# A change to a kernel

A Trainium2 kernel in raw Bass. Each change is traced through the code before it is run; then its result is given, and at the end why.

## The inputs

From the reference program:

~~~python
kernel_name = 'mk_adaln_attn_ffn_d1_seqx_r8_47c608'
~~~

The reference program's inputs, by name, type and shape:

~~~text
x: float32 [64, 32, 512]
itok_Bx16_0_63: int32 [64, 16]
itok_B_207_1644: int32 [64]
itok_B_0_30: int32 [64]
L0_cond_Wq: float32 [4096, 512]
L0_cond_Wk: float32 [1024, 512]
L0_cond_Wv: float32 [1024, 512]
L0_cond_Wo: float32 [512, 4096]
L0_cond_q_norm_w: float32 [128]
L0_cond_k_norm_w: float32 [128]
L0_cond_k_cache: float32 [64, 32, 8, 128]
L0_cond_v_cache: float32 [64, 32, 8, 128]
L0_attn_w_qkv: float32 [6144, 512]
L0_attn_w_dense: float32 [512, 4096]
L0_cond2_weights: float32 [32, 32, 32]
L0_ffn_W_base: float32 [512, 512]
L0_ffn_b_base: float32 [512]
L0_ffn_W_gate: float32 [8, 512]
L0_ffn_A: float32 [8, 16, 512]
L0_ffn_B: float32 [8, 512, 16]
~~~

## The kernel

This version passes the check below. Parts that the changes do not touch are left out, as marked.

~~~python
import math
from contextlib import ExitStack
import numpy as np
import concourse.bass as bass
from concourse import mybir
F32 = mybir.dt.float32
F32R = mybir.dt.float32r
BF16 = mybir.dt.bfloat16
I32 = mybir.dt.int32
ACT = mybir.ActivationFunctionType
ALU = mybir.AluOpType
AX = mybir.AxisListType
B, S, HID = 64, 32, 512
TOK = B * S
P = 128
D, HQ, HK = 128, 32, 8
G = HQ // HK
PAGES, PSIZE, NPP = 64, 32, 16
L = PSIZE * NPP
KC = HID // P
TILES = TOK // P
# ... lines 22 to 25 left out
E, R = 8, 16
ER = E * R
# ... lines 28 to 31 left out
HALF = D // 2
GS = G * S
def split_product(pe, out, a_hi, a_lo, b_hi, b_lo, start, stop):
    pe.matmul(out, a_hi, b_hi, start=start, stop=False)
    pe.matmul(out, a_hi, b_lo, start=False, stop=False)
    return pe.matmul(out, a_lo, b_hi, start=False, stop=stop)
def cached_loads(nc, c, scratch):
# ... lines 39 to 44 left out
    def gather_k(pool, b, slot):
        for half in range(2):
            first = half * NPP // 2
            page = nc.values_load_multi_w_load_instructions(
                c["table"][0:1, bass.ds(b * NPP + first, NPP // 2)], engines=(mybir.EngineType.Pool,), min_val=0, max_val=PAGES - 1,
                skip_runtime_bounds_check_because="the reference's indices lie in the pool")[1]
            for k in range(NPP // 2):
                m = pool.tensor_copy(k_slots[slot][:, first + k, :], k_pool[:, bass.ds(page[k], 1), :].rearrange("p o n -> p (o n)"))
        m.then_inc(c["k_gathered"], 1)
    c.update(load_q=load_q, load_k_own=load_k_own, gather_k=gather_k)
def stage1(nc, c, a, scratch):
    UN = TILES // 2
# ... lines 57 to 60 left out
    with ExitStack() as opened:
        hold = opened.enter_context
# ... lines 63 to 84 left out
        w_loaded = hold(nc.semaphore("w_loaded"))
# ... lines 86 to 103 left out
        ident_step = hold(nc.semaphore("ident_step"))
# ... lines 105 to 127 left out
        def _(sp):
# ... lines 129 to 139 left out
            for s in range(SEQ):
                r = slice(s * S, (s + 1) * S)
# ... lines 142 to 148 left out
            def load_pool(part, piece, pieces):
                size = quarter // pieces
                first = part * quarter + piece * size
                cols = slice(first, first + size)
                sp.dma_start(k_pool[:, cols], a["kpool"][:, cols]).then_inc(c["pool_loaded"], 16)
# ... lines 154 to 200 left out
        def _(pool):
            pool.memset(c["ident"][:, :], 0.0).then_inc(ident_step, 1)
            for s in range(SEQ):
                pool.wait_ge(ident_step, s + 1)
                pool.iota(c["tok_i"][s * S:(s + 1) * S, :], pattern=[[0, 1]], base=0, channel_multiplier=1).then_inc(ident_step, 1)
            pool.wait_ge(ident_step, SEQ + 1)
            pool.iota(key_i[:, :], pattern=[[1, L]], base=0, channel_multiplier=0).then_inc(ident_step, 1)
            pool.wait_ge(ident_step, SEQ + 2)
            pool.affine_select(out=c["ident"][:, :], in_=c["ident"][:, :], compare_op=ALU.not_equal, fill=1.0,
                               base=0, pattern=[[-1, P]], channel_multiplier=1).then_inc(ident_step, 1)
# ... lines 211 to 225 left out
        def _(act):
            act.sem_inc(turned_done, 2)
            act.sem_inc(squared, 1)
            def x_high(span):
                toks = slice(span * SPAN, (span + 1) * SPAN)
                act.wait_ge(x_loaded[span % 2], 16 * (span // 2 + 1))
                act.activation(x_hi[:, :, toks], x_raw[:, span % 2, :, :], ACT.Copy).then_inc(x_hi_done, 1)
            def split(slot, load, q):
                part = slice(q * 512, (q + 1) * 512)
                if q == 0:
                    act.wait_ge(w_loaded, load * 16 + 16)
                act.activation(w_hi[slot][:, part], w_raw[:, part], ACT.Copy).then_inc(w_hi_done, 1)
# ... lines 238 to 250 left out
            def turn_copy(r, half, u):
                act.wait_ge(turn_done, r + 3)
                act.wait_ge(store_free[u % 2], half * 16 + 16)
                for t in range(2):
                    src = ps_turn[:, u % 2, t, :].rearrange("p (g b s) -> p g b s", g=G, b=SEQ)
                    dst = turned[:, u % 2, t * 512:(t + 1) * 512].rearrange("p (b g s) -> p g b s", g=G, b=SEQ)
                    m = act.activation(dst, src, ACT.Copy)
                m.then_inc(turned_done, 1)
            def v_copy(n, u, stores):
                act.wait_ge(proj_done, n + 1)
                act.wait_ge(store_free[u % 2], stores * 16 + 16)
                for t in range(2):
                    m = act.activation(turned[:, u % 2, t * 512:(t + 1) * 512], ps_proj[:, u % 2, t, :], ACT.Copy)
# ... lines 264 to 305 left out
        def _(dve):
# ... lines 307 to 311 left out
            def x_low(span):
                toks = slice(span * SPAN, (span + 1) * SPAN)
                dve.wait_ge(x_hi_done, span + 1)
                dve.tensor_tensor(x_lo[:, :, toks], x_raw[:, span % 2, :, :], x_hi[:, :, toks].bitcast(F32), ALU.subtract).then_inc(x_lo_done, 1)
            def split(blk, slot, q):
                part = slice(q * 512, (q + 1) * 512)
                dve.wait_ge(w_hi_done, blk * KC + q + 1)
                m = dve.tensor_tensor(w_lo[slot][:, part], w_raw[:, part], w_hi[slot][:, part].bitcast(F32), ALU.subtract)
# ... lines 320 to 336 left out
            step(dve.tensor_scalar(turns, turns, magic, None, ALU.subtract))
# ... lines 338 to 357 left out
            for tab, row in ((tab_q, wq_row), (tab_k, wk_row)):
                for half in range(2):
                    cols = slice(half * HALF, (half + 1) * HALF)
                    other = slice((1 - half) * HALF, (2 - half) * HALF)
                    def w(part):
                        return row[:, part].rearrange("p (o f) -> p o f", o=1).to_broadcast([P, TILES, HALF])
                    step(dve.tensor_tensor(tab[:, 0, :, cols], cos_t, w(cols), ALU.mult))
                    step(dve.tensor_tensor(tab[:, 1, :, cols], sin_t, w(other), ALU.mult))
# ... lines 366 to 386 left out
            def rotate(r, u, tab, norms):
                tiles = slice(2 * u, 2 * u + 2)
# ... lines 389 to 394 left out
                for half in range(2):
                    cols = slice(half * HALF, (half + 1) * HALF)
                    other = slice((1 - half) * HALF, (2 - half) * HALF)
                    m = dve.tensor_tensor(sin4[:, :, :, cols], rows4[:, :, :, other],
                                          tab[:, 1, tiles, cols].rearrange("p t (o d) -> p t o d", o=1).to_broadcast([P, 2, G, HALF]), ALU.mult)
# ... lines 400 to 444 left out
        def _(pe):
            def project(n, blk, slot, u):
# ... lines 447 to 457 left out
                for t in range(2):
                    cols = slice((2 * u + t) * P, (2 * u + t + 1) * P)
                    for k in range(KC):
                        w = slice(k * 512, (k + 1) * 512)
                        m = split_product(pe, ps_proj[:, u % 2, t, :], x_hi[:, k, cols], x_lo[:, k, cols],
# ... lines 463 to 492 left out
def stage2(nc, hold, c, a, scratch):
    with ExitStack() as opened:
        place = opened.enter_context
# ... lines 496 to 530 left out
        def sync(sp):
            def load_v_pages(b, slot, half):
                first = half * NPP // 2
                page = nc.values_load_multi_w_load_instructions(
                    c["table"][0:1, bass.ds(b * NPP + first, NPP // 2)], engines=(mybir.EngineType.SP,), min_val=0, max_val=PAGES - 1,
                    skip_runtime_bounds_check_because="the reference's indices lie in the pool")[1]
                for k in range(NPP // 2):
                    sp.dma_start(v_all[:, slot, first + k, :], a["vpool"][bass.ds(page[k], 1)].rearrange("o p n -> p (o n)")
# ... lines 539 to 542 left out
            def pair_of(i, first, last):
                for j in range(2):
                    b = i * 2 + j
                    if not (first and j == 0) and not (last and j == 1):
# ... lines 547 to 553 left out
        def gpsimd(pool):
# ... lines 555 to 569 left out
            def four_of(i, first, last):
                for j in range(SEQ):
                    b = i * SEQ + j
                    begun = not (first and j == 0)
                    if not (last and j >= 2):
# ... lines 575 to 578 left out
                    if begun and not (last and j == SEQ - 1):
# ... lines 580 to 592 left out
        def scalar(act, heads):
# ... lines 594 to 600 left out
            def normalise(n, k):
                act.wait_ge(inv_done, n + 1)
                act.activation(probs[:, k % BUF, :], probs[:, k % BUF, :], ACT.Copy, scale=inv[:, k % BUF:k % BUF + 1]).then_inc(w_done, 1)
            def copy_o(grp, slot, stores):
# ... lines 605 to 607 left out
                act.activation(o_t[:, slot, :, :], ps_o[:, :, 0:GS], ACT.Copy).then_inc(o_copied, 1)
            def pair_of(i, first, last):
                for k in range(2 * HK):
                    n, g = i * 2 * HK + k, k // G
                    exps(n, k)
                    if k % G == G - 1 and not (first and g < 2):
                        copy_o(i * 4 + g - 2, g % 2, i * 2 + g // 2 - 1)
                    if not (first and k == 0):
# ... lines 616 to 621 left out
            for g in range(G):
                heads["first_w_high"](act, g)
            copy_o(GROUPS - 2, 0, B - 1)
            for k in range(2):
                heads["h_high"](act, 0, k)
            copy_o(GROUPS - 1, 1, B - 1)
        def vector(dve):
# ... lines 629 to 649 left out
            def pair_of(i, first, last):
                for k in range(2 * HK):
                    n, g = i * 2 * HK + k, k // G
                    if k % HK == 2 and not (last and k > HK):
                        reach_of(i * 2 + k // HK + 1, 1 - k // HK)
                    lowest(n, k, i * 2 + k // HK)
                    if not (first and k == 0):
                        inverse(n - 1, k - 1)
                    if not (first and k < 2):
# ... lines 659 to 666 left out
        def tensor(pe):
            def scores(n, k, b):
# ... lines 669 to 675 left out
                for pages, cols in ((slice(0, SPLIT), slice(LOW, 512)), (slice(SPLIT, NPP + 1), slice(512, LOW + KEYS))):
                    for q in range(SEQ):
                        head = e * SEQ + q
                        m = pe.matmul(ps_scores[q * S:(q + 1) * S, k % 2, cols], q_slots[j][:, head, r * S:(r + 1) * S],
                                      k_slots[j][:, pages, head * PSIZE:(head + 1) * PSIZE], start=True, stop=True)
                m.then_inc(scores_done, 1)
            def values(grp, g, loads, pages):
                e, j = g % 2, g // 2
                if pages[0] == 0:
                    if e == 0:
                        pe.wait_ge(v_loaded[j], loads * 16 * NPP + 16 * NPP)
                        pe.wait_ge(v_own_loaded[j], loads * 16 + 16)
                    pe.wait_ge(turned_w, grp * G + G)
                    pe.wait_ge(o_copied, grp + 1)
                for t in pages:
                    for q in range(SEQ):
                        rows = slice(q * S, (q + 1) * S)
# ... lines 693 to 697 left out
            def pair_of(i, first):
                for k in range(0, 2 * HK, 2):
# ... lines 700 to 702 left out
                    if not (first and g < 2):
# ... lines 704 to 711 left out
def over_heads(nc, hold, name, tiles, w_in, heads, result, tokens_first, copies, h_free, bank_ready, seam=False, ready=None, loads=None,
               cached=None, high_parts=None, low_parts=None):
    w_raw, w_hi, w_lo, h_raw, h_hi, h_lo, ps = (tiles[k] for k in ("w_raw", "w_hi", "w_lo", "h_raw", "h_hi", "h_lo", "ps"))
    w_loaded = [hold(nc.semaphore(f"{name}_w_loaded{k}")) for k in range(2)]
# ... lines 716 to 719 left out
    h_lo_done = hold(nc.semaphore(f"{name}_h_lo_done"))
    unit_done = hold(nc.semaphore(f"{name}_unit_done"))
    bank_free = hold(nc.semaphore(f"{name}_bank_free"))
    UN = 2 * NT
    LAST = HK // 2 - 1
    def load_w(sp, grp, slot):
        sp.dma_start(w_raw[slot][:, :, :], w_in[bass.ds(grp, 1)].rearrange("o p (g n) -> p (o g) n", g=G)).then_inc(w_loaded[slot], 16)
    def load_h(sp, grp, span, slot):
        if cached and isinstance(grp, int) and grp == 0:
            for k in range(2):
                sp.wait_ge(cached["o_store_free"][k], 16 * BS * (span + 1))
        sp.dma_start(h_raw[slot][:, :, :], heads[span * BS:(span + 1) * BS, :, bass.ds(grp, 1), :]
                     .rearrange("b p o n -> p b (o n)")).then_inc(h_loaded[slot], 16)
    def sync(sp):
        if not seam:
            sp.wait_ge(cached["k_gathered"], B)
            load_w(sp, 0, 0)
# ... lines 737 to 753 stand in the diff
    def first_w_high(act, g):
        if g == 0:
            act.wait_ge(w_loaded[0], 16)
        m = act.activation(w_hi[0][:, g, :], w_raw[0][:, g, :], ACT.Copy)
        if g == G - 1:
            m.then_inc(w_hi_done, 1)
    def h_high(act, i, k):
        n = i * UN + k
        act.wait_ge(h_loaded[k % 2], i * (UN * 8) + (k // 2) * 16 + 16)
        if not isinstance(n, int) or n >= 2:
            act.wait_ge(unit_done, n - 1)
        else:
            act.wait_ge(*h_free[n])
        act.activation(h_hi[k % 2][:, :, :].rearrange("p g (b s) -> p b g s", s=S),
                       h_raw[k % 2][:, :, :].rearrange("p b (g s) -> p b g s", s=S), ACT.Copy).then_inc(h_hi_done, 1)
    def scalar(act):
        def split_w(slot, load):
            act.wait_ge(w_loaded[slot], load * 16 + 16)
            act.activation(w_hi[slot][:, :, :], w_raw[slot][:, :, :], ACT.Copy).then_inc(w_hi_done, 1)
        def groups(i, first, last):
            if high_parts and last:
                high_parts(act)
            for k in range(2 if first else 0, UN):
                h_high(act, i, k)
                if k % NT == 2 and not (last and k > NT):
# ... lines 779 to 783 left out
    def w_low(dve, grp, slot):
        dve.wait_ge(w_hi_done, grp + 1)
        dve.tensor_tensor(w_lo[slot][:, :, :], w_raw[slot][:, :, :], w_hi[slot][:, :, :].bitcast(F32), ALU.subtract).then_inc(w_lo_done, 1)
    def h_low(dve, n, slot):
        dve.wait_ge(h_hi_done, n + 1)
        dve.tensor_tensor(h_lo[slot][:, :, :].rearrange("p g (b s) -> p b g s", s=S),
                          h_raw[slot][:, :, :].rearrange("p b (g s) -> p b g s", s=S),
                          h_hi[slot][:, :, :].bitcast(F32).rearrange("p g (b s) -> p b g s", s=S),
                          ALU.subtract).then_inc(h_lo_done, 1)
# ... lines 793 to 796 left out
    def vector(dve):
        if not seam:
            first_low(dve)
        def groups(i, last):
            for k in range(UN):
                n = i * UN + k
                if not (last and k == UN - 1):
                    h_low(dve, n + 1, (k + 1) % 2)
                if k % NT == 2 and not (last and k > NT):
# ... lines 806 to 816 left out
                if low_parts and last and k == 0:
# ... lines 818 to 822 left out
    def unit(pe, i, k, parts=range(4)):
        n = i * UN + k
        w, s = k // NT, k % 2
        if parts[0] == 0:
            if k % NT == 0:
                pe.wait_ge(w_lo_done, i * 2 + k // NT + 1)
            pe.wait_ge(h_lo_done, n + 1)
            pe.wait_ge(bank_free, n + 1)
        for j in parts:
            if isinstance(n, int) and (n, j) in bank_ready:
                pe.wait_ge(*bank_ready[n, j])
            cols = slice(j * P, (j + 1) * P)
            for g in range(G):
                if tokens_first:
                    m = split_product(pe, ps[s][j], h_hi[s][:, g, cols], h_lo[s][:, g, cols],
                                      w_hi[w][:, g, :], w_lo[w][:, g, :], g == 0, g == G - 1)
                else:
                    m = split_product(pe, ps[s][j], w_hi[w][:, g, cols], w_lo[w][:, g, cols],
# ... lines 841 to 843 left out
    def tensor(pe):
        for k in range(1 if seam else 0, UN):
# ... lines 846 to 849 left out
    return dict(sync=sync, scalar=scalar, vector=vector, tensor=tensor, load_w=load_w, load_h=load_h, first_w_high=first_w_high,
                h_high=h_high, first_low=first_low, unit=unit, h_lo_done=h_lo_done)
def values_of_y(nc, a, scratch, y, y_hi, y_lo, first_w):
    with ExitStack() as opened:
        hold = opened.enter_context
        BANKS = 6
        w_raw = hold(nc.sbuf_tensor("yv_w_raw", [P, KC, HK * D], F32))
# ... lines 857 to 860 left out
        w_loaded = [hold(nc.semaphore(f"yv_w_loaded{k}")) for k in range(2)]
        w_hi_done = hold(nc.semaphore("yv_w_hi_done"))
        w_lo_done = hold(nc.semaphore("yv_w_lo_done"))
        y_hi_done = hold(nc.semaphore("yv_y_hi_done"))
        y_lo_done = hold(nc.semaphore("yv_y_lo_done"))
# ... lines 866 to 871 left out
        def _(sp):
            for half in range(2):
                cols = slice(half * 512, (half + 1) * 512)
                sp.dma_start(w_raw[:, :, cols], a["wv2"].rearrange("p (k n) -> p k n", k=KC)[:, :, cols]).then_inc(w_loaded[half], 16)
# ... lines 876 to 883 left out
        def _(act):
            def y_high(span):
                toks = slice(span * SPAN, (span + 1) * SPAN)
                act.activation(y_hi[:, :, toks], y[:, :, toks], ACT.Copy).then_inc(y_hi_done, 1)
            y_high(0)
            for half in range(2):
                cols = slice(half * 512, (half + 1) * 512)
                act.wait_ge(w_loaded[half], 16)
                act.activation(w_hi[:, :, cols], w_raw[:, :, cols], ACT.Copy).then_inc(w_hi_done, 1)
            for t in range(TILES):
                if t % 4 == 0 and t // 4 + 1 < NT:
                    y_high(t // 4 + 1)
# ... lines 896 to 898 left out
                act.activation(rows[:, t % 3, 0:512], ps_v[:, t * 2 % BANKS, :], ACT.Copy).then_inc(by_act, 1)
        @block.vector
        def _(dve):
            def y_low(span):
                toks = slice(span * SPAN, (span + 1) * SPAN)
                dve.wait_ge(y_hi_done, span + 1)
                dve.tensor_tensor(y_lo[:, :, toks], y[:, :, toks], y_hi[:, :, toks].bitcast(F32), ALU.subtract).then_inc(y_lo_done, 1)
            y_low(0)
            for half in range(2):
                cols = slice(half * 512, (half + 1) * 512)
                dve.wait_ge(w_hi_done, half + 1)
                dve.tensor_tensor(w_lo[:, :, cols], w_raw[:, :, cols], w_hi[:, :, cols].bitcast(F32), ALU.subtract).then_inc(w_lo_done, 1)
            for t in range(TILES):
                if t % 4 == 0 and t // 4 + 1 < NT:
                    y_low(t // 4 + 1)
# ... lines 914 to 918 left out
        def _(pe):
            for t in range(TILES):
                toks = slice(t * P, (t + 1) * P)
                if t % 4 == 0:
                    pe.wait_ge(y_lo_done, t // 4 + 1)
                for half in range(2):
                    cols = slice(half * 512, (half + 1) * 512)
# ... lines 926 to 929 left out
                    for k in range(KC):
                        m = split_product(pe, ps_v[:, (t * 2 + half) % BANKS, :], y_hi[:, k, toks], y_lo[:, k, toks],
                                          w_hi[:, k, cols], w_lo[:, k, cols], k == 0, k == KC - 1)
                    m.then_inc(v_done, 1)
def stage4(nc, hold, c, a, scratch, y_hi, y_lo, w_raw, w_loaded):
    with ExitStack() as opened:
        place = opened.enter_context
# ... lines 937 to 964 left out
        UN = 2 * NT
        PJ = 5
        STEPS = 8
        LAST = HK // 2 - 1
        def sync(sp, heads):
# ... lines 970 to 972 left out
                src = scratch["v"][k % NT * SPAN:(k % NT + 1) * SPAN, bass.ds(grp * D, D)]
                sp.dma_start(v_r[:, k % 2, :, :], src.rearrange("(j p) d -> p j d", p=P)).then_inc(v_loaded[k % 2], 16)
            load_v(0, 0)
            load_v(0, 1)
            heads["load_w"](sp, 0, 0)
            def groups(i, last):
                for k in range(UN):
                    n = i * UN + k
                    if k % NT == 0 and not (last and k > 0):
                        sp.wait_ge(w_lo_done, i * 2 + k // NT + 1)
                        sp.dma_start(w_raw[:, :, :].rearrange("p k n -> p (k n)"),
                                     a["w2"][bass.ds(i * 2 + k // NT + 1, 1)].rearrange("o p n -> p (o n)")).then_inc(w_loaded, 16)
# ... lines 985 to 990 stand in the diff
                    dst = scratch["aT"][k % NT * BS:(k % NT + 1) * BS, :, bass.ds(i * 2 + k // NT, 1), :]
                    sp.dma_start(dst.rearrange("b p o n -> p b (o n)"), o_t[:, k % 2, :, :]).then_inc(store_free[k % 2], 16)
                    if last and NT <= k < NT + 2:
                        sp.wait_ge(w_lo_done, HK)
                        sp.wait_ge(store_free[k % 2], 32)
                        heads["load_h"](sp, 0, k - NT, k - NT)
            with sp.Fori(0, LAST) as i:
                groups(i, False)
            groups(LAST, True)
            for k in range(2):
                sp.wait_ge(store_free[k], 16 + 16 * HK * NT // 2)
        def scalar(act, heads):
            act.sem_inc(o_free, 1)
            act.sem_inc(proj_free, 2)
            def split_w(grp, slot):
                act.wait_ge(w_loaded, grp * 16 + 16)
                act.activation(w_hi[:, slot, :, :], w_raw[:, :, :], ACT.Copy).then_inc(w_hi_done, 1)
            def copies(n, k, parts):
                for r in parts:
                    act.wait_ge(proj_done, n * PJ + r + 1)
                    src = ps_proj[:, (k * PJ + r) % 2, :]
                    if r < G:
                        m = act.activation(q_t[:, k % 2, :, r, :], src.rearrange("p (b s) -> p b s", s=S), ACT.Copy)
                    else:
                        m = act.activation(k_t[:, k % 2, :], src, ACT.Copy)
                    m.then_inc(proj_free, 1)
            split_w(0, 0)
            copies(0, 0, range(PJ))
            def groups(i, last):
                for k in range(UN):
                    n = i * UN + k
                    if not (last and k == UN - 1):
                        copies(n + 1, k + 1, range(1))
                    act.wait_ge(soft_step, n * STEPS + 4)
                    act.activation(probs[:, :, :], scores[:, :, :], ACT.Exp, scale=SCALE).then_inc(exp_done, 1)
                    if k % NT == 1 and not (last and k > NT):
                        split_w(i * 2 + k // NT + 1, 1 - k // NT)
                    if last and k == NT:
                        for g in range(G):
# ... lines 1030 to 1037 stand in the diff
                        m = act.activation(o_t[:, k % 2, q:BS:SEQ, :], ps_o[:, q, :, :], ACT.Copy)
                    m.then_inc(o_free, 1)
            with act.Fori(0, LAST) as i:
                groups(i, False)
            groups(LAST, True)
        def vector(dve, heads):
            def split_w(grp, slot):
                dve.wait_ge(w_hi_done, grp + 1)
                dve.tensor_tensor(w_lo[:, slot, :, :], w_raw[:, :, :], w_hi[:, slot, :, :].bitcast(F32),
                                  ALU.subtract).then_inc(w_lo_done, 1)
            split_w(0, 0)
            def over_keys(col):
                return col.rearrange("p (b o) -> p b o", o=1).to_broadcast([P, BS, S])
            def groups(i, last):
                for k in range(UN):
                    n = i * UN + k
                    base = n * STEPS
# ... lines 1055 to 1058 left out
                    dve.wait_ge(soft_step, base + 1)
                    dve.tensor_tensor(scores[:, :, :], scores[:, :, :], causal, ALU.add).then_inc(soft_step, 1)
                    dve.wait_ge(soft_step, base + 2)
                    dve.tensor_reduce(top[:, :], scores[:, :, :], AX.X, ALU.max).then_inc(soft_step, 1)
                    dve.wait_ge(soft_step, base + 3)
                    dve.tensor_tensor(scores[:, :, :], scores[:, :, :], over_keys(top[:, :]), ALU.subtract).then_inc(soft_step, 1)
                    dve.wait_ge(exp_done, n + 1)
                    dve.tensor_reduce(total[:, :], probs[:, :, :], AX.X, ALU.add).then_inc(soft_step, 1)
                    dve.wait_ge(soft_step, base + 5)
                    dve.reciprocal(inv[:, :], total[:, :]).then_inc(soft_step, 1)
                    dve.wait_ge(soft_step, base + 6)
                    dve.tensor_tensor(weights[:, :].rearrange("p (b s) -> p b s", s=S), probs[:, :, :], over_keys(inv[:, :]),
                                      ALU.mult).then_inc(soft_step, 1)
                    dve.wait_ge(soft_step, base + 7)
                    dve.transpose(weights_t[:, :, :].rearrange("p r n -> p (r n)"), weights[:, :]).then_inc(soft_step, 1)
                    if k % NT == 1 and not (last and k > NT):
                        split_w(i * 2 + k // NT + 1, 1 - k // NT)
                    if last and k == UN - 2:
                        heads["first_low"](dve)
# ... lines 1078 to 1080 left out
        def tensor(pe, heads):
            def project(n, k, grp, parts):
# ... lines 1083 to 1085 left out
                for r in parts:
                    pe.wait_ge(proj_free, n * PJ + r + 1)
                    for q in range(KC):
                        cols = slice(r * D, (r + 1) * D)
                        toks = slice(span * SPAN, (span + 1) * SPAN)
                        m = split_product(pe, ps_proj[:, (k * PJ + r) % 2, :], w_hi[:, w, q, cols], w_lo[:, w, q, cols],
# ... lines 1092 to 1105 left out
            def groups(i, last):
                for k in range(UN):
                    n = i * UN + k
                    s = k % 2
                    more = not (last and k == UN - 1)
                    if more:
                        project(n + 1, k + 1, i * 2 + (k + 1) // NT, range(PJ))
                    else:
                        heads["unit"](pe, 0, 0, range(3))
# ... lines 1115 to 1117 left out
                    for j in range(4):
                        for q in range(SEQ):
                            rows = slice(q * S, (q + 1) * S)
                            m = pe.matmul(ps_o[:, q, j, :], v_r[rows, s, j, :], weights_t[rows, j, :], start=True, stop=True)
                    m.then_inc(pv_done, 1)
                    if more:
                        score(n + 1, 1 - s)
                    else:
                        heads["unit"](pe, 0, 0, range(3, 4))
            for i in range(LAST):
                groups(i, False)
            groups(LAST, True)
    return dict(sync=sync, scalar=scalar, vector=vector, tensor=tensor, proj_done=proj_done, soft_step=soft_step, o_free=o_free,
                units=HK * NT, projections=PJ, steps=STEPS)
def stage6(nc, c, a, x2, mixed, f, out):
    with ExitStack() as opened:
        hold = opened.enter_context
# ... lines 1135 to 1142 stand in the diff
        hw = hold(nc.sbuf_tensor("s6_hw", [P, TILES, ER], F32))
        hw_hi = hold(nc.sbuf_tensor("s6_hw_hi", [P, 2, P], F32R))
        hw_lo = hold(nc.sbuf_tensor("s6_hw_lo", [P, 2, P], F32R))
        done = hold(nc.sbuf_tensor("s6_done", [P, 2, HID], F32))
        ps_y = hold(nc.psum_tensor("s6_ps_y", [P, 4, 512], F32))
        ps_g = hold(nc.psum_tensor("s6_ps_g", [P, 2, 512], F32))
# ... lines 1149 to 1154 stand in the diff
        g_copied = hold(nc.semaphore("s6_g_copied"))
        exp_in = hold(nc.semaphore("s6_exp_in"))
        exp_out = hold(nc.semaphore("s6_exp_out"))
        hw_done = hold(nc.semaphore("s6_hw_done"))
        t_done = hold(nc.semaphore("s6_t_done"))
        hw_hi_done = hold(nc.semaphore("s6_hw_hi_done"))
        hw_lo_done = hold(nc.semaphore("s6_hw_lo_done"))
        out_done = hold(nc.semaphore("s6_out_done"))
        biased = hold(nc.semaphore("s6_biased"))
        added = hold(nc.semaphore("s6_added"))
        stored = [hold(nc.semaphore(f"s6_stored{k}")) for k in range(2)]
        block = hold(nc.Block())
        QUART = TILES // 4
        @block.sync
        def _(sp):
            for t in range(TILES):
                sp.wait_ge(added, t + 1)
                sp.dma_start(out[t * P:(t + 1) * P, :], done[:, t % 2, :]).then_inc(stored[t % 2], 16)
            for k in range(2):
                sp.wait_ge(stored[k], 16 * TILES // 2)
        @block.scalar
        def _(act):
# ... lines 1177 to 1182 stand in the diff
                act.wait_ge(t_done, t + 1)
                act.activation(hw_hi[:, t % 2, :], ps_t[:, t % 2, 0:P], ACT.Copy).then_inc(hw_hi_done, 1)
        @block.vector
        def _(dve):
            steps = [0]
            def step(m):
                steps[0] += 1
                m.then_inc(step_done, 1)
                dve.wait_ge(step_done, steps[0])
            def copy_g(t):
                dve.wait_ge(g_done, t + 1)
                dve.tensor_copy(gate_h[:, t, :], ps_g[:, t % 2, 0:E + ER]).then_inc(g_copied, 1)
            for t in range(TILES):
                dve.wait_ge(y_hi_done, t + 1)
                dve.tensor_tensor(y_low[:, t, :], ps_y[:, t % 4, :], y_high[:, t, :].bitcast(F32), ALU.subtract).then_inc(y_lo_done, 1)
                if t >= 2:
                    copy_g(t - 2)
            for t in (TILES - 2, TILES - 1):
                copy_g(t)
            dve.wait_ge(g_copied, TILES)
            dve.wait_ge(order_set, 1)
            logits = gate_h[:, :, 0:E]
            def wide(col):
                return col[:, :].rearrange("p (t o) -> p t o", o=1).to_broadcast([P, TILES, E])
            step(dve.tensor_copy(order[:, :], order_i[:, :]))
            rank = order[:, :].rearrange("p (o e) -> p o e", o=1).to_broadcast([P, TILES, E])
            for k in range(2):
                src = logits if k == 0 else pick[3][:, :, :]
                step(dve.tensor_reduce(best[k][:, :], src, AX.X, ALU.max))
                step(dve.tensor_tensor(pick[k][:, :, :], src, wide(best[k]), ALU.is_equal))
                step(dve.tensor_tensor(pick[k][:, :, :], pick[k][:, :, :], rank, ALU.mult))
# ... lines 1214 to 1218 left out
            step(dve.tensor_tensor(best[2][:, :], best[1][:, :], best[0][:, :], ALU.subtract))
# ... lines 1220 to 1227 left out
            def low_of(t):
                dve.wait_ge(hw_hi_done, t + 1)
                dve.tensor_tensor(hw_lo[:, t % 2, :], ps_t[:, t % 2, 0:P], hw_hi[:, t % 2, :].bitcast(F32), ALU.subtract).then_inc(hw_lo_done, 1)
            for part in range(4):
                tiles = slice(part * QUART, (part + 1) * QUART)
                dve.tensor_tensor(hw[:, tiles, :].rearrange("p t (e r) -> p (t e) r", r=R),
                                  gate_h[:, tiles, E:].rearrange("p t (e r) -> p t e r", r=R),
                                  pick[2][:, tiles, :].rearrange("p t (e o) -> p t e o", o=1).to_broadcast([P, QUART, E, R]),
                                  ALU.mult).then_inc(hw_done, 1)
                if part < 2:
                    low_of(part)
            dve.wait_ge(loaded, 64)
            def bias_of(t):
                dve.tensor_tensor(x2[:, t, :], x2[:, t, :], bias[:, :], ALU.add).then_inc(biased, 1)
# ... lines 1242 to 1271 stand in the diff
                if t >= 2:
                    gate(t - 2)
            for t in (TILES - 2, TILES - 1):
                gate(t)
            def base(t):
                if t >= 4:
                    pe.wait_ge(added, t - 3)
                for k in range(KC):
                    cols = slice(k * P, (k + 1) * P)
                    split_product(pe, ps_y[:, t % 4, :], y_high[:, t, cols], y_low[:, t, cols], wb[1][:, k, :], wb[2][:, k, :], k == 0, False)
            def turn(t):
                pe.wait_ge(hw_done, t // QUART + 1)
# ... lines 1284 to 1301 stand in the diff
        ident = hold(nc.sbuf_tensor("ident", [P, P], F32))
        tok_i = hold(nc.sbuf_tensor("tok_i", [P, 1], I32))
        tok_f = hold(nc.sbuf_tensor("tok_f", [P, 1], F32))
        subj = hold(nc.sbuf_tensor("subj", [P, TILES], I32))
        table = hold(nc.sbuf_tensor("table", [1, B * NPP], I32))
        causal = hold(nc.sbuf_tensor("causal", [P, S], F32))
        own_seq = hold(nc.sbuf_tensor("own_seq", [P, SEQ], F32))
        c = dict(ident=ident, tok_i=tok_i, tok_f=tok_f, subj=subj, table=table, causal=causal, own_seq=own_seq)
        with ExitStack() as parts:
            keep = parts.enter_context
            c.update(k_pool=keep(nc.sbuf_tensor("k_pool", [P, PAGES * HK * PSIZE], F32)),
                     pool_loaded=keep(nc.semaphore("pool_loaded")),
# ... lines 1314 to 1319 left out
            with ExitStack() as early:
                first = early.enter_context
                c["early_tiles"] = dict(
                    w_raw=first(nc.sbuf_tensor("w_raw", [P, KC * 512], F32)),
                    w_hi0=first(nc.sbuf_tensor("w_hi0", [P, KC * 512], F32R)), w_lo0=first(nc.sbuf_tensor("w_lo0", [P, KC * 512], F32R)),
                    turning=first(nc.sbuf_tensor("turning", [P, 2, 1024], F32)),
                    by_cos=first(nc.sbuf_tensor("by_cos", [P, 1024], F32)), by_sin=first(nc.sbuf_tensor("by_sin", [P, 1024], F32)),
                    squares=first(nc.sbuf_tensor("squares", [P, 8, D], BF16)))
# ... lines 1328 to 1333 left out
        def head_tile(place, name, k):
            return place(nc.sbuf_tensor(f"{name}{k}", [P, G, HID], F32 if "raw" in name else F32R))
# ... lines 1336 to 1339 left out
        with ExitStack() as parts:
            y_hi = parts.enter_context(nc.sbuf_tensor("y_hi", [P, KC, TOK], F32R))
            y_lo = parts.enter_context(nc.sbuf_tensor("y_lo", [P, KC, TOK], F32R))
        with ExitStack() as parts:
# ... lines 1344 to 1351 left out
                if beside:
                    place(nc.sbuf_tensor(f"s5_beside_{name}{k}", [P, beside], F32))
            x2 = place(nc.sbuf_tensor("x2", [P, TILES, HID], F32))
            for name in ("w_raw", "w_hi", "w_lo", "h_hi"):
                place5(name, 1)
            for name in ("w_raw", "w_hi", "w_lo", "h_raw"):
                place5(name, 0)
            place5("h_raw", 1, 512)
            place5("h_hi", 0, 512 + KC * 5 * D)
            place5("h_lo", 0, 512)
            place5("h_lo", 1, 512)
            mix = place(nc.sbuf_tensor("s6_mix", [P, TILES, S], F32))
# ... lines 1364 to 1370 stand in the diff
        mix_loaded = hold(nc.semaphore("s6_mix_loaded"))
        with ExitStack() as parts:
# ... lines 1373 to 1378 stand in the diff
        with ExitStack() as parts:
            place = parts.enter_context
            pairs = [[head_tile(place, f"s3_h_{part}", k) for part in ("hi", "lo")] for k in range(2)]
            s3_tiles.update(h_hi=[pair[0] for pair in pairs], h_lo=[pair[1] for pair in pairs])
            s3_ps = place(nc.psum_tensor("s3_ps", [P, 2, 4, 512], F32))
            s3_tiles["ps"] = [[s3_ps[:, k, j, :] for j in range(4)] for k in range(2)]
        over3 = over_heads(nc, hold, "s3", s3_tiles, a["wo"], scratch["oT"],
                           lambda span, j: y[:, j, span * SPAN:(span + 1) * SPAN], tokens_first=False, copies=True, cached=cached,
                           h_free=[(cached["shift_done"], B * HK), (cached["pv_done"], 2 * B - 2)],
                           bank_ready={(0, 0): (cached["shift_done"], B * HK), (1, 0): (cached["o_copied"], 2 * B + 1)})
        with nc.Block() as block:
            @block.sync
# ... lines 1391 to 1405 left out
            def _(pe):
                cached["tensor"](pe)
                over3["tensor"](pe)
        with ExitStack() as parts:
            w_raw = parts.enter_context(nc.sbuf_tensor("s4_w_raw", [P, KC, 5 * D], F32))
            w_loaded = hold(nc.semaphore("s4_w_loaded"))
            values_of_y(nc, a, scratch, y, y_hi, y_lo, (w_raw, w_loaded))
            seam = stage4(nc, hold, c, a, scratch, y_hi, y_lo, w_raw, w_loaded)
        last = seam["units"] * seam["projections"]
        with ExitStack() as parts:
            place = parts.enter_context
            s5_ps = [place(nc.psum_tensor(f"s5_ps{k}", [P, n, 512], F32)) for k, n in enumerate((3, 4, 1))]
# ... lines 1418 to 1424 stand in the diff
        def residual_and_mixes(pool):
            pool.wait_ge(seam["proj_done"], last)
            for span in range(NT):
                pool.dma_start(x2[:, span * 4:(span + 1) * 4, :], a["x"][span * SPAN:(span + 1) * SPAN, :].rearrange("(t p) n -> p t n", p=P)
                               ).then_inc(x_loaded[span], 16)
            pool.wait_ge(seam["o_free"], seam["units"] + 1)
            for t in range(TILES):
                pool.indirect_dma_start(out=mix[:, t, :], out_offset=None, in_=a["mix"],
                                        in_offset=bass.IndirectOffsetOnAxis(ap=c["subj"][:, t:t + 1], axis=0)
                                        ).then_inc(mix_loaded, 16)
            pool.iota(f["order_i"][:, :], pattern=[[-1, E]], base=E, channel_multiplier=0).then_inc(f["order_set"], 1)
            pool.wait_ge(mix_loaded, 16 * TILES)
            for s in range(SEQ):
                m = pool.tensor_tensor(f["mix_bd"][:, :, s * S:(s + 1) * S], mix[:, :, :],
                                       c["own_seq"][:, s:s + 1].rearrange("p (o q) -> p o q", o=1).to_broadcast([P, TILES, S]), ALU.mult)
            m.then_inc(f["mix_done"], 1)
# ... lines 1441 to 1452 stand in the diff
                           copies=False, seam=True, ready=x_loaded, loads=loads, high_parts=high_parts, low_parts=low_parts,
                           h_free=[(seam["proj_done"], last - NT * seam["projections"]), (seam["proj_done"], last)],
                           bank_ready={(0, 3): (seam["soft_step"], (seam["units"] - 1) * seam["steps"] + 1), (1, 0): (seam["o_free"], seam["units"] + 1)})
        with nc.Block() as block:
            @block.sync
            def _(sp):
                seam["sync"](sp, over5)
                over5["sync"](sp)
            @block.gpsimd
            def _(pool):
                residual_and_mixes(pool)
            @block.scalar
            def _(act):
                seam["scalar"](act, over5)
                over5["scalar"](act)
            @block.vector
            def _(dve):
                seam["vector"](dve, over5)
                over5["vector"](dve)
            @block.tensor
            def _(pe):
                seam["tensor"](pe, over5)
                over5["tensor"](pe)
        stage6(nc, c, a, x2, mixed, f, out)
def kernel(x, itok_Bx16_0_63, itok_B_207_1644, itok_B_0_30, L0_cond_Wq, L0_cond_Wk, L0_cond_Wv, L0_cond_Wo,
# ... lines 1478 to 1483 left out
    x = np.asarray(x).reshape(TOK, HID)
    wv = np.asarray(L0_cond_Wv).reshape(2, SEQ, D, HID).transpose(1, 0, 2, 3).reshape(HK * D, HID)
    w1 = np.concatenate([wv[:512], np.asarray(L0_cond_Wq), np.asarray(L0_cond_Wk), wv[512:]], 0)
    wqkv = np.asarray(L0_attn_w_qkv)
    w2 = np.concatenate([wqkv[:HQ * D].reshape(HK, G * D, HID), wqkv[HQ * D:(HQ + HK) * D].reshape(HK, D, HID)], 1)
    arrays = {
# ... lines 1490 to 1501 left out
        "wo": laid(np.asarray(L0_cond_Wo).reshape(HID, HK, G, D).transpose(1, 3, 2, 0)).reshape(HK, D, G * HID),
        "w2": laid(w2.reshape(HK, 5 * D, KC, P).transpose(0, 3, 2, 1)).reshape(HK, P, KC * 5 * D),
        "wv2": laid(wqkv[(HQ + HK) * D:].reshape(HK * D, KC, P).transpose(2, 1, 0)).reshape(P, KC * HK * D),
        "wd": laid(np.asarray(L0_attn_w_dense).reshape(HID, HK, G, D).transpose(1, 3, 2, 0)).reshape(HK, D, G * HID),
        "mix": laid(L0_cond2_weights).reshape(S * S, S),
        "wb": laid(np.asarray(L0_ffn_W_base).reshape(HID, KC, P).transpose(2, 1, 0)).reshape(P, KC * HID),
        "wga": laid(np.concatenate([np.asarray(L0_ffn_W_gate), np.asarray(L0_ffn_A).reshape(ER, HID)], 0)
                    .reshape(E + ER, KC, P).transpose(2, 1, 0)).reshape(P, KC * (E + ER)),
        "lb": laid(np.asarray(L0_ffn_B).transpose(0, 2, 1)).reshape(ER, HID),
        "bias": laid(L0_ffn_b_base).reshape(1, HID),
# ... lines 1512 to 1514 left out
    out = nc.dram_tensor("out", (TOK, HID), F32, kind="ExternalOutput").ap()
# ... lines 1516 to 1525 left out
    return r.results[0]["out"].reshape(B, S, HID)
~~~

## The check

Each version is built for the chip and then run in the instruction-level simulator with its race detector on. The run must end, and the outputs must be finite and agree with the reference within bounds. A version can fail by a data race, a semaphore race, a deadlock, NaN or inf, wrong values, a read of memory that it has not written, or a refusal by the build. The simulator fills memory that was never written with NaN and refuses most reads of bytes that still belong to an earlier tile.

## Change 1, to the kernel above

~~~diff
--- before.py
+++ after.py
@@ -737,17 +737,17 @@
             load_h(sp, 0, 0, 0)
             load_h(sp, 0, 1, 1)
         load_w(sp, 1, 1)
-        if loads:
-            loads(sp)
         def groups(i, first, last):
             for k in range(UN):
                 if k % NT == 1 and not last:
                     sp.wait_ge(w_lo_done, i * 2 + k // NT + 1)
                     load_w(sp, i * 2 + k // NT + 2, k // NT)
-                if not (last and k >= UN - 2) and not (seam and first and k == 0):
+                if not (last and k >= UN - 2) and not (seam and first and k < 2):
                     sp.wait_ge(h_lo_done, i * UN + k + 1)
                     load_h(sp, i * 2 + (k + 2) // NT, (k + 2) % NT, k % 2)
         groups(0, True, False)
+        if loads:
+            loads(sp)
         with sp.Fori(1, LAST) as i:
             groups(i, False, False)
         groups(LAST, False, True)
@@ -985,6 +985,8 @@
                     if last and k == UN - 1:
                         sp.wait_ge(heads["h_lo_done"], 1)
                         heads["load_h"](sp, 0, 2, 0)
+                        sp.wait_ge(heads["h_lo_done"], 2)
+                        heads["load_h"](sp, 0, 3, 1)
                     sp.wait_ge(o_free, n + 2)
                     if not (last and k >= UN - 2):
                         load_v(i * 2 + (k + 2) // NT, k + 2)
@@ -1030,8 +1032,8 @@
                             heads["first_w_high"](act, g)
                     if not (last and k == UN - 1):
                         copies(n + 1, k + 1, range(1, PJ))
-                    if last and k >= UN - 2:
-                        heads["h_high"](act, 0, k - (UN - 2))
+                    if last and k in (UN - 3, UN - 1):
+                        heads["h_high"](act, 0, int(k == UN - 1))
                     act.wait_ge(pv_done, n + 1)
                     act.wait_ge(store_free[k % 2], i * (UN * 8) + (k // 2) * 16 + 16)
                     for q in range(SEQ):
@@ -1135,8 +1137,8 @@
         mix_bd, bias, order_i = f["mix_bd"], f["bias"], f["order_i"]
         wb, wga, lb = f["wb"], f["wga"], f["lb"]
         loaded, mix_done, order_set, split_done = f["loaded"], f["mix_done"], f["order_set"], f["split_done"]
-        y_high, y_low = mixed
-        gate_h = hold(nc.sbuf_tensor("s6_gate_h", [P, TILES, E + ER], F32))
+        y_plain, y_high, y_low = mixed
+        gate_h = f["gate_h"]
         pick = [hold(nc.sbuf_tensor(f"s6_pick{k}", [P, TILES, E], F32)) for k in range(4)]
         best = [hold(nc.sbuf_tensor(f"s6_best{k}", [P, TILES], F32)) for k in range(4)]
         order = hold(nc.sbuf_tensor("s6_order", [P, E], F32))
@@ -1149,6 +1151,7 @@
         ps_t = hold(nc.psum_tensor("s6_ps_t", [P, 2, 512], F32))
         step_done = hold(nc.semaphore("s6_step"))
         y_done = hold(nc.semaphore("s6_y_done"))
+        y_copied = hold(nc.semaphore("s6_y_copied"))
         y_hi_done = hold(nc.semaphore("s6_y_hi_done"))
         y_lo_done = hold(nc.semaphore("s6_y_lo_done"))
         g_done = hold(nc.semaphore("s6_g_done"))
@@ -1177,6 +1180,7 @@
             for t in range(TILES):
                 act.wait_ge(y_done, t + 1)
                 act.activation(y_high[:, t, :], ps_y[:, t % 4, :], ACT.Copy).then_inc(y_hi_done, 1)
+                act.activation(y_plain[:, t, :], ps_y[:, t % 4, :], ACT.Copy).then_inc(y_copied, 1)
             act.wait_ge(exp_in, 1)
             act.activation(best[2][:, :], best[2][:, :], ACT.Exp).then_inc(exp_out, 1)
             for t in range(TILES):
@@ -1242,30 +1246,30 @@
             bias_of(0)
             bias_of(1)
             for t in range(TILES):
-                if t + 2 < TILES:
-                    low_of(t + 2)
-                    bias_of(t + 2)
                 dve.wait_ge(biased, t + 1)
                 dve.wait_ge(out_done, t + 1)
                 if t >= 2:
                     dve.wait_ge(stored[t % 2], 16 * (t // 2))
                 dve.tensor_tensor(done[:, t % 2, :], x2[:, t, :], ps_y[:, t % 4, :], ALU.add).then_inc(added, 1)
+                if t + 2 < TILES:
+                    low_of(t + 2)
+                    bias_of(t + 2)
         @block.tensor
         def _(pe):
             pe.wait_ge(mix_done, 1)
-            pe.wait_ge(split_done, 3)
+            pe.wait_ge(split_done, 2)
+            pe.wait_ge(loaded, 64)
             def gate(t):
-                pe.wait_ge(y_lo_done, t + 1)
+                pe.wait_ge(y_copied, t + 1)
                 if t >= 2:
                     pe.wait_ge(g_copied, t - 1)
                 for k in range(KC):
-                    cols = slice(k * P, (k + 1) * P)
-                    m = split_product(pe, ps_g[:, t % 2, 0:E + ER], y_high[:, t, cols], y_low[:, t, cols],
-                                      wga[1][:, k, :], wga[2][:, k, :], k == 0, k == KC - 1)
+                    m = pe.matmul(ps_g[:, t % 2, 0:E + ER], y_plain[:, t, k * P:(k + 1) * P], wga[:, k, :], start=(k == 0), stop=(k == KC - 1))
                 m.then_inc(g_done, 1)
             for t in range(TILES):
                 if t >= 4:
                     pe.wait_ge(y_lo_done, t - 3)
+                    pe.wait_ge(y_copied, t - 3)
                 for k in range(KC):
                     m = pe.matmul(ps_y[:, t % 4, k * P:(k + 1) * P], x2[:, t, k * P:(k + 1) * P], mix_bd[:, t, :], start=True, stop=True)
                 m.then_inc(y_done, 1)
@@ -1284,18 +1288,20 @@
                 if t >= 2:
                     pe.wait_ge(hw_lo_done, t - 1)
                 pe.transpose(ps_t[:, t % 2, 0:P], hw[:, t, :], c["ident"][:, :]).then_inc(t_done, 1)
-            for t in range(4):
+            pe.wait_ge(y_lo_done, TILES)
+            for t in range(3):
                 base(t)
             for t in range(2):
                 turn(t)
+            base(3)
             for t in range(TILES):
-                if 1 <= t and t + 3 < TILES:
-                    base(t + 3)
                 pe.wait_ge(hw_lo_done, t + 1)
                 split_product(pe, ps_y[:, t % 4, :], hw_hi[:, t % 2, :], hw_lo[:, t % 2, :], lb[1][:, :], lb[2][:, :],
                               False, True).then_inc(out_done, 1)
                 if t + 2 < TILES:
                     turn(t + 2)
+                if 1 <= t and t + 3 < TILES:
+                    base(t + 3)
 def build(nc, a, out, scratch):
     with ExitStack() as opened:
         hold = opened.enter_context
@@ -1364,7 +1370,8 @@
             f = dict(mix_bd=place(nc.sbuf_tensor("s6_mix_bd", [P, TILES, P], F32)),
                      wb=[place(nc.sbuf_tensor(f"s6_wb{k}", [P, KC, HID], F32R if k else F32)) for k in range(3)],
                      lb=[place(nc.sbuf_tensor(f"s6_lb{k}", [P, HID], F32R if k else F32)) for k in range(3)],
-                     wga=[place(nc.sbuf_tensor(f"s6_wga{k}", [P, KC, E + ER], F32R if k else F32)) for k in range(3)],
+                     wga=place(nc.sbuf_tensor("s6_wga", [P, KC, E + ER], F32)),
+                     gate_h=place(nc.sbuf_tensor("s6_gate_h", [P, TILES, E + ER], F32)),
                      bias=place(nc.sbuf_tensor("s6_bias", [P, HID], F32)),
                      order_i=place(nc.sbuf_tensor("s6_order_i", [P, E], I32)))
         f.update({k: hold(nc.semaphore(f"s6_{k}")) for k in ("high_done", "split_done", "loaded", "mix_done", "order_set")})
@@ -1373,6 +1380,8 @@
             place = parts.enter_context
             place(nc.sbuf_tensor("under_mixed", [P, TILES, HID], F32))
             mixed = [place(nc.sbuf_tensor(f"s6_y_{part}", [P, TILES, HID], F32R)) for part in ("hi", "lo")]
+            place(nc.sbuf_tensor("under_y_plain", [P, 4352], F32))
+            mixed.insert(0, place(nc.sbuf_tensor("s6_y_plain", [P, TILES, HID], F32)))
         hold(nc.sbuf_tensor("lower", [P, 2 * KC * TOK], F32))
         y = hold(nc.sbuf_tensor("y", [P, KC, TOK], F32))
         x_loaded = [hold(nc.semaphore(f"x2_loaded{k}")) for k in range(NT)]
@@ -1418,7 +1427,7 @@
             s5_tiles["ps"] = [[s5_ps[0][:, 0, :], s5_ps[0][:, 1, :], s5_ps[2][:, 0, :], s5_ps[0][:, 2, :]],
                               [s5_ps[1][:, j, :] for j in range(4)]]
         def loads(sp):
-            sp.dma_start(f["wga"][0][:, :, :].rearrange("p k n -> p (k n)"), a["wga"]).then_inc(f["loaded"], 16)
+            sp.dma_start(f["wga"][:, :, :].rearrange("p k n -> p (k n)"), a["wga"]).then_inc(f["loaded"], 16)
             sp.dma_start(f["wb"][0][:, :, :].rearrange("p k n -> p (k n)"), a["wb"]).then_inc(f["loaded"], 16)
             sp.dma_start(f["lb"][0][:, :], a["lb"]).then_inc(f["loaded"], 16)
             sp.dma_start(f["bias"][:, :], a["bias"].to_broadcast([P, HID])).then_inc(f["loaded"], 16)
@@ -1441,12 +1450,11 @@
         def high_parts(act):
             act.wait_ge(f["loaded"], 64)
             act.activation(f["wb"][1][:, :, :], f["wb"][0][:, :, :], ACT.Copy).then_inc(f["high_done"], 1)
-            act.activation(f["wga"][1][:, :, :], f["wga"][0][:, :, :], ACT.Copy).then_inc(f["high_done"], 1)
             act.activation(f["lb"][1][:, :], f["lb"][0][:, :], ACT.Copy).then_inc(f["high_done"], 1)
         def low_parts(dve):
-            dve.wait_ge(f["high_done"], 3)
-            for raw, high, low in (f["wb"], f["wga"]):
-                dve.tensor_tensor(low[:, :, :], raw[:, :, :], high[:, :, :].bitcast(F32), ALU.subtract).then_inc(f["split_done"], 1)
+            dve.wait_ge(f["high_done"], 2)
+            raw, high, low = f["wb"]
+            dve.tensor_tensor(low[:, :, :], raw[:, :, :], high[:, :, :].bitcast(F32), ALU.subtract).then_inc(f["split_done"], 1)
             raw, high, low = f["lb"]
             dve.tensor_tensor(low[:, :], raw[:, :], high[:, :].bitcast(F32), ALU.subtract).then_inc(f["split_done"], 1)
         over5 = over_heads(nc, hold, "s5", s5_tiles, a["wd"], scratch["aT"], lambda span, j: x2[:, span * 4 + j, :], tokens_first=True,
~~~

### Trace

1. Hunks in order.
 - over_heads sync: `loads(sp)` moves behind `groups(0, True, False)`; the seam skip grows from k == 0 to k < 2.
 - stage4 sync: the last unit adds a wait for h_lo_done 2 and `load_h(sp, 0, 3, 1)`.
 - stage4 scalar: `h_high(0, 0)` moves from k = UN-2 to UN-3; `h_high(0, 1)` stays at UN-1.
 - stage6 tiles: new `y_plain`; `gate_h` moves into `f`; new semaphore y_copied.
 - stage6 scalar: a second read of ps_y[t % 4] into y_plain.
 - stage6 vector: `low_of` and `bias_of` move behind the add.
 - stage6 tensor: waits on split_done 2 and loaded 64, one fp32 matmul per k in `gate`, a y_copied wait, and `base` reordered behind a y_lo_done wait.
 - build: one `wga`, `gate_h` in `f`, `under_y_plain` of 4352 words; high and low parts lose wga.

2. Are the h loads still counted right? NT = 4, UN = 8, LAST = 3. Stage 4 loads spans 0 and 1 at k = 4 and 5, then spans 2 and 3 at k = 7 into slots 0 and 1. The s5 trips k = 0 and 1 skip; k = 2 waits h_lo_done 3 and loads group 1, span 0, slot 0. `h_high` at k = 3 wants h_loaded[1] at 32, which is the second load of slot 1. For s3 seam is False, so nothing changes there.

3. Can SP hang on h_lo_done 2 before the last store? That count comes from `h_low(dve, n + 1, ...)` at n = 0 in s5's vector, after DVE ends stage 4. It needs h_hi_done 2 from `h_high(act, 0, 1)`, which ACT issues at k = 7 ahead of its o_t copy. That needs h_loaded[1] 16 (issued at k = 5) and proj_done at last. DVE's last softmax needs PE and ACT, not SP's last store. PE's unit 0 needs h_lo_done 1, made by `first_low` at k = 6. No cycle is found.

4. Does load_h of span 3 read landed data? Head 0, span 3 is unit 3, stored through store_free[1]. At k = 5 SP waited for unit 29's copy, before which ACT waited store_free[1] at 3*64 + 2*16 + 16 = 240, covering the earlier stores of that slot through unit 27. The order reaches SP through o_free. The h_raw[1] overwrite follows both reads, ACT's through h_hi_done and DVE's through h_lo_done.

5. Is `h_high(0, 0)` too early at k = 5? Its h_free wait is proj_done 160 - 20 = 140, the end of unit 27, the last unit of head 6 and so of weight slot 0. The load of slot 0 is issued at SP's k = 4 after unit 28's copy, which ACT has passed. `place5("h_hi", 0, 512 + KC * 5 * D)` fits a tile over slot 0 of stage 4's w_hi with slot 1 skipped, though the placement lines are left out. The explicit wait names the region's last reader, so the lost implicit wait is not needed.

6. loads: they write wga, wb, lb and bias later than before, after SP's final store waits. ACT waits loaded 64 only in the last group, and SP issues the loads before its loop, so the wait is met. The four DMAs share a semaphore, and every wait is for the full 64.

7. Space. Constants: 128 + 1 + 1 + 16 + 1024 + 32 + 4 = 1206 words. lower and y: 24576. Tiles above y: 2560 + 5120 + 2560 + 2560 = 12800; mix 512. f: 2048 + 6144 + 1536 + 544 + 2176 + 512 + 8 = 12968. The sum is 52062 words, 208248 bytes, against about 208 KiB. Left-out lines could add tiles, but the printed ones fit by about 4,500 bytes.

8. Does y_plain overlap live bytes? It starts 4352 words above the top of y and ends at 12544, below mix at 12800. Stage 6's own tiles, after gate_h left, are 512 + 64 + 8 + 2048 + 256 + 256 + 1024 = 4168 words, under 4352. x2 lies under under_mixed. wga, wb, lb, bias and gate_h lie above 12800. The h tiles beneath belong to the finished previous block.

9. high_done now gets 2 increments (wb, lb) and DVE waits 2; split_done gets 2 and PE waits 2. wga is read raw, so PE's new loaded 64 wait orders it. The gate operands are both fp32 in SBUF, and 136 output columns fit a bank. `gate(t)` waits y_copied t + 1, and the order of y_plain is closed there.

10. Bank reuse of ps_y: mm(4) waits y_lo_done 1 and y_copied 1; mm(15) waits 12 of each. Before `base(0)` overwrites bank 0, PE has y_lo_done 16, and gate(15) waited y_copied 16. Both readers are done. y_high and y_low are covered by the same waits.

11. Do the PE and DVE tails deadlock? DVE makes low_of(0) and low_of(1) first. PE t = 0: hw_lo_done 1, out_done 1, then turn(2) on hw_lo_done 1. DVE adds tile 0, then low_of(2). PE t = 1: out_done 2, turn(3), base(4) waits added 1, made from out_done 1. Middle t = 7: base(10) waits added 7, the add of tile 6, needing out_done 7 from trip 6. Last: t = 12 does base(15) on added 12; t = 15 needs low_of(15), issued after the add of tile 13. All advance. hw_hi and hw_lo of slot t % 2 are rewritten only after turn(t + 2), which follows split t on PE.

12. The new ACT read: after y_hi_done, DVE runs `y_low` from ps_y[:, t % 4, :] while ACT runs `y_plain` from the same bank. Is that a conflict? Nothing orders the two, and both only read. The bytes cannot change, so no read-write race exists. The Trainium skill's PSUM page says ScalarE and VectorE reads of one bank and quadrant collide on the chip, reads against reads included. The check is a simulator run; whether its detector counts two reads as a bank conflict is not shown. This stays open as the main risk.

13. Counts, layout, order and progress all close; values only gain precision, since the gate now uses unsplit fp32. The riskiest new access is the y_plain read of ps_y beside DVE's read. Its reuse is closed by `pe.wait_ge(y_copied, t - 3)`, and its overlap with another read is no data hazard. The forecast is a pass, with a bank conflict as the alternative.

Verdict before the run: it passes the check (chance of passing: 64 in 100).

### Result

The version failed with a data race.

~~~text
PsumBankConflict: PSUM bank conflict (core 0): DVE READ(s6_ps_y) and the earlier Activation READ(s6_ps_y) both use PSUM bank 0, partitions 0-31, and nothing orders them: the earlier instruction is Activation instruction #2495 and engine DVE is only synchronized with Activation instructions through #2494.
Prior Instruction I-29344 : ACT Activation out=[dt.float32@s6_y_plain_set:[[8192, 128], [1, 512]]] in=[dt.float32@s6_ps_y_set:[[2048, 128], [1, 512]], 0, 1, 0] func=ActivationFunctionType.Copy  update:S[s6_y_copied]++1
Current Instruction I-29427 : DVE TensorTensor wait:S[s6_y_hi_done]>=1 out=[dt.float32r@s6_y_lo_set:[[8192, 128], [1, 512]]] in=[dt.float32@s6_ps_y_set:[[2048, 128], [1, 512]], dt.float32@s6_y_hi_set:[[8192, 128], [1, 512]]] op=AluOpType.subtract  update:S[s6_y_lo_done]++1
~~~

## Trying a fix

Step 12 found this conflict. Activation #2495 is the tile 0 `y_plain` copy; DVE's `y_low` subtract waits only for s6_y_hi_done 1, synchronizing it through #2494. Both read bank 0 of s6_ps_y. DVE must also wait for `y_copied` before its read.

~~~diff
--- before.py
+++ after.py
@@ -1199,4 +1199,5 @@
             for t in range(TILES):
                 dve.wait_ge(y_hi_done, t + 1)
+                dve.wait_ge(y_copied, t + 1)
                 dve.tensor_tensor(y_low[:, t, :], ps_y[:, t % 4, :], y_high[:, t, :].bitcast(F32), ALU.subtract).then_inc(y_lo_done, 1)
                 if t >= 2:
~~~

For tile t, y_copied reaches t + 1 only when ACT's second read has completed, so DVE's read of that bank follows both ACT reads. ACT's copies need only y_done, and PE reuses a bank after y_lo_done and y_copied, so no cycle appears and the next ACT read of the bank stays ordered. No count or tile size changes. What remains is a later fault in the reordered tail, or in left-out lines; the printed waits there close, so a pass is likely. Chance of passing: 88 in 100.

The patched version passed the check.

The run confirms that `dve.wait_ge(y_copied, t + 1)` clears the conflict and that no later fault stops the check; the patched version was not run on a chip. The patch cures the fault and keeps every part of the change. It gives up the overlap of DVE's `y_low` subtract with ACT's `y_plain` copy. Another place to mend is the ACT side, by making the copy that increments `y_hi_done` the second one.

## Why change 1 failed

The deciding rule, in the Trainium skill's PSUM page and enforced by the check, is that two engines may not use one bank and quadrant together, reads included.

In the passing kernel `y_high` was ACT's only read of the tile's bank here, so `y_hi_done` ordered DVE behind it.

A chip would likely be harmed too: the page says overlapping ScalarE and VectorE reads raise `PSUM_COLLISION` and mostly return wrong data. Overlap is likely, as both reads may start when the `y_high` copy completes.

The trace in hindsight. Step 12 saw the unordered pair, then argued "The bytes cannot change, so no read-write race exists" and left it open because "whether its detector counts two reads as a bank conflict is not shown". Step 13 then hardened this into "its overlap with another read is no data hazard". Both judge by bytes, whereas the PSUM rule that step 12 cites is about banks. With `.then_inc(y_hi_done, 1)` on the copy before the `y_plain` copy and DVE waiting on that semaphore alone, a forbidden pair followed before the run.

What step 13 says of `pe.wait_ge(y_copied, t - 3)` holds, but that wait orders PE's reuse of the bank and not DVE's read beside ACT's. The recounted numbers hold: 240 in step 4, 140 in step 5, 208248 bytes in step 7, 4168 words in step 8. The patched version passed, so the check shows no second fault.

To carry over. When a second PSUM read is added on one engine behind the instruction that signals another engine reading the same bank, check that the signal covers the new read; two reads from different engines that nothing orders conflict by bank and quadrant even though no byte changes.
